# A change to a kernel

A Trainium2 kernel in Tile. Each change is traced through the code before it is run; then its result is given, and at the end why.

## The inputs

From the reference program:

~~~python
kernel_name = 'mk_adaln_d2_jaxref_r8_508d01'
~~~

The reference program's inputs, by name, type and shape:

~~~text
L0_attn_x: float32 [32, 256, 128]
L0_attn_Wq: float32 [128, 128]
L0_attn_bq: float32 [128]
L0_attn_Wk: float32 [128, 128]
L0_attn_bk: float32 [128]
L0_attn_Wv: float32 [128, 128]
L0_attn_bv: float32 [128]
L0_attn_Wo: float32 [128, 128]
L0_attn_bo: float32 [128]
L0_attn_slopes: float32 [16]
L0_ffn_router_weight: float32 [128, 16]
L0_ffn_gate_up_proj: float32 [16, 128, 128]
L0_ffn_gate_up_proj_bias: float32 [16, 128]
L0_ffn_down_proj: float32 [16, 64, 128]
L0_ffn_down_proj_bias: float32 [16, 128]
L0_c: float32 [32, 128]
L0_wmod: float32 [128, 768]
L1_attn_W_query: float32 [16, 128, 8]
L1_attn_W_key: float32 [16, 128, 8]
L1_attn_W_val: float32 [16, 128, 8]
L1_attn_W_out: float32 [16, 8, 128]
L1_ffn_router_w: float32 [16, 128]
L1_ffn_Wg: float32 [16, 128, 64]
L1_ffn_Wu: float32 [16, 128, 64]
L1_ffn_Wd: float32 [16, 64, 128]
L1_ffn_Sg: float32 [128, 256]
L1_ffn_Su: float32 [128, 256]
L1_ffn_Sd: float32 [256, 128]
L1_ffn_shared_gate_w: float32 [128, 1]
L1_c: float32 [32, 128]
L1_wmod: float32 [128, 768]
~~~

## The kernel

This version passes the check below. Parts that the changes do not touch are left out, as marked.

~~~python
import math
from contextlib import ExitStack
import concourse.bass as bass
import concourse.tile as tile
from concourse import mybir
from concourse.masks import make_identity
from concourse._compat import with_exitstack
F32 = mybir.dt.float32
U32 = mybir.dt.uint32
I32 = mybir.dt.int32
AF = mybir.ActivationFunctionType
ALU = mybir.AluOpType
AX = mybir.AxisListType
PSUM = bass.MemoryType.PSUM
B, S, D = 32, 256, 128
H, HD = 16, 8
E, FI, FS = 16, 64, 256
EPS = 1e-5
P = 128
CB = 2
CT = CB * S
NT = CT // P
NCHUNK = B // CB
NQ = S // P
G, J, R = 2, 8, 16
ST, A, W = 4, 2, 32
R_ROW, R_COL = HD, HD + 1
# ... lines 28 to 34 stand in the diff
        self.k = k
        self.first, self.end = GROUPS[k]
        self.l = self.first // NCHUNK
        self.tokens = (self.end - self.first) * CT
        self.stride = self.tokens + P
        self.rows = E * self.stride + P
        self.tiles = 2 * self.tokens // P + E
        self.batches = self.tiles // NT
HR = D + 1
H_W = D
TILES = 2 * 8 * CT // P + E
# ... lines 46 to 48 left out
def two_layers(
    ctx: ExitStack,
    tc: tile.TileContext,
    x: bass.AP,
    cT0: bass.AP,
    cT1: bass.AP,
    wmod0: bass.AP,
    wmod1: bass.AP,
    vecs: bass.AP,
    bv: bass.AP,
    sel: bass.AP,
    wq0: bass.AP,
    wk0: bass.AP,
    wv0: bass.AP,
    wo0: bass.AP,
    wr0: bass.AP,
    wg0: bass.AP,
    wu0: bass.AP,
    wd0: bass.AP,
    bd0: bass.AP,
    wq1: bass.AP,
    wk1: bass.AP,
    wv1: bass.AP,
    wo1: bass.AP,
    wr1: bass.AP,
    wg1: bass.AP,
    wu1: bass.AP,
    wd1: bass.AP,
    sg1: bass.AP,
    su1: bass.AP,
    sd1: bass.AP,
    out: bass.AP,
):
    nc = tc.nc
    scale = 1.0 / math.sqrt(HD)
    et = mybir.EngineType
    const = ctx.enter_context(tc.tile_pool(name="const", bufs=1))
    work = ctx.enter_context(tc.tile_pool(name="work", bufs=2))
    once = ctx.enter_context(tc.tile_pool(name="once", bufs=1))
    small = ctx.enter_context(tc.tile_pool(name="small", bufs=2))
    expp = ctx.enter_context(tc.tile_pool(name="expp", bufs=4))
    psc = ctx.enter_context(tc.tile_pool(name="psc", bufs=1, space=PSUM))
    ppv = ctx.enter_context(tc.tile_pool(name="ppv", bufs=1, space=PSUM))
    mm = ctx.enter_context(tc.tile_pool(name="pmm", bufs=1, space=PSUM))
    pe_ = ctx.enter_context(tc.tile_pool(name="pex", bufs=1, space=PSUM))
    dram = ctx.enter_context(tc.tile_pool(name="dram", bufs=1, space=bass.MemoryType.DRAM))
    groups = [Group(k) for k in range(len(GROUPS))]
    hs = [dram.tile([g.rows, HR], F32, tag=f"hs{g.k}", name=f"hs{g.k}") for g in groups]
    ys = [dram.tile([P * g.tiles, D], F32, tag=f"ys{g.k}", name=f"ys{g.k}") for g in groups]
    rows = [dram.tile([B, 7 * D], F32, tag=f"rows{l}", name=f"rows{l}") for l in range(2)]
    bgt = dram.tile([E, 2, FI], F32, tag="bgt", name="bgt")
    ctx.enter_context(
        tc.manual_schedule(engines={et.PE, et.Activation, et.DVE, et.Pool, et.SP})
    )
    early, behind_, late = {}, {}, {}
    def plan(at, where_, f, *args):
        where_.setdefault(at, []).append((f, args))
# ... lines 106 to 111 left out
    def loaded_at(step, name, src, shape):
        t = place_for(name, shape)
        plan(step, early, nc.sync.dma_start, t, src)
# ... lines 115 to 117 left out
    wms_ = once.tile([P, E, 2 * FI], F32, tag="wgu", name="wms").rearrange("p e n -> p (e n)")
# ... lines 119 to 127 left out
    xs.append(loaded("x1", x_rows(1), [P, NT, D]))
    for c in range(2, NCHUNK):
        xs.append(loaded_at(16 * (c - 2) - 7, f"x{c}", x_rows(c), [P, NT, D]))
    wo = [loaded_at(-9, "wo0", wo0, [P, D])]
    bvc = loaded_at(-9, "bvc", bv.rearrange("(p n) -> p n", n=1), [P, 1])
    plan(-8, early, nc.sync.dma_start, wms[0][:, 2 * D :], wmod0[:, 2 * D :])
    wr = [loaded_at(-5, "wr0", wr0, [P, E])]
    plan(-4, early, nc.sync.dma_start, cts[1], cT1)
    plan(-3, early, nc.sync.dma_start, wms[1], wmod1)
    wq.append(loaded_at(40, "wq1", wq1, [P, G * P]))
    wk.append(loaded_at(41, "wk1", wk1, [P, G * P]))
    wv.append(loaded_at(42, "wv1", wv1, [P, D]))
    wo.append(loaded_at(43, "wo1", wo1, [P, D]))
    wr1g = place_for("wr1g", [P, E + 1])
    plan(44, early, nc.sync.dma_start, wr1g[:, :E], wr1)
    wr.append(wr1g)
    sg = loaded_at(45, "sg1", sg1, [P, FS])
    su = loaded_at(46, "su1", su1, [P, FS])
    sd = loaded_at(47, "sd1", sd1, [P, 2, D])
    ident = const.tile([P, P], F32, tag="ident", name="ident")
    make_identity(nc, ident)
    mhalf = const.tile([P, NT], F32, tag="mhalf", name="mhalf")
    nc.gpsimd.memset(mhalf, -0.5)
    pos = once.tile([P, NT, FI], F32, tag="s", name="pos").rearrange("p q n -> p (q n)")
    nc.gpsimd.iota(pos, [[1, S]], base=0, channel_multiplier=0, allow_small_or_imprecise_dtypes=True)
    iota_e = const.tile([P, NT, E], F32, tag="iota_e", name="iota_e")
    vaug = [
        const.tile([P, NT, G * ST, A, W], F32, tag=f"vaug{i}", name=f"vaug{i}") for i in range(2)
    ]
    mpad = [const.tile([P, G, NQ, J, R], F32, tag=f"mpad{i}", name=f"mpad{i}") for i in range(2)]
    bqs = const.tile([P, G], F32, tag="bqs", name="bqs")
    masks = const.tile([P, A], F32, tag="masks", name="masks")
    kones = const.tile([P, A], F32, tag="kones", name="kones")
    chosen = const.tile([P, NCHUNK, NT, 2], F32, tag="chosen", name="chosen")
    rowed = const.tile([P, NCHUNK, 2, NT], F32, tag="rowed", name="rowed")
    kadd = const.tile([P, G, S], F32, tag="kadd", name="kadd")
    ones = const.tile([P, P], F32, tag="ones", name="ones")
    part = const.tile([P, 1], F32, tag="part", name="part")
    below = const.tile([P, P], F32, tag="below", name="below")
    ebase = {
        s_: const.tile([P, NT, E], F32, tag=f"ebase{s_}", name=f"ebase{s_}")
        for s_ in sorted({g.stride for g in groups})
    }
    empty = const.tile([P, HR], F32, tag="empty", name="empty")
    tile0 = const.tile([E, TILES], F32, tag="tile0", name="tile0")
    upto = const.tile([E, E], F32, tag="upto", name="upto")
    aT = const.tile([FI + 1, NT, P], F32, tag="aT", name="aT")
    def constants_1():
# ... lines 176 to 180 left out
        nc.vector.tensor_reduce(
            masks, ident.rearrange("p (j a r) -> p a j r", a=A, r=R), AX.XY, ALU.add
# ... lines 183 to 188 left out
    def constants_2():
        for i in range(2):
            nc.gpsimd.memset(vaug[i], 0.0)
            for a in range(A):
                nc.gpsimd.memset(vaug[i][:, :, :, a, a * R + HD : a * R + HD + 1], 1.0)
    def constants_3():
        nc.gpsimd.iota(part, [[0, 1]], base=0, channel_multiplier=1, allow_small_or_imprecise_dtypes=True)
        nc.gpsimd.memset(ones, 1.0)
        nc.gpsimd.iota(iota_e, [[0, NT], [1, E]], base=0, channel_multiplier=0, allow_small_or_imprecise_dtypes=True)
        nc.gpsimd.memset(empty, 0.0)
        nc.gpsimd.iota(tile0, [[P, TILES]], base=0, channel_multiplier=0, allow_small_or_imprecise_dtypes=True)
        nc.gpsimd.memset(aT[FI : FI + 1], 2.0)
        nc.vector.tensor_scalar(below, pos[:, :P], part, None, ALU.is_gt)
        for s_, t in ebase.items():
            nc.vector.tensor_scalar(t, iota_e, float(s_), None, ALU.mult)
        nc.vector.tensor_scalar(upto, pos[:E, :E], part[:E], None, ALU.is_ge)
        nc.vector.tensor_copy(wr1g[:, E : E + 1], vec[:, V_SG : V_SG + 1])
        for g in groups:
            nc.sync.dma_start(hs[g.k][E * g.stride :, :], empty)
    scattered = [[] for _ in groups]
    returned = [[] for _ in groups]
    def apart(ins, group, kept):
        tc.declare_no_dep(ins.ins, group=group, reason="rows of their own")
        tc.add_to_no_dep_group(group, ins.ins)
        kept.append(ins.ins)
    def behind(ins, kept):
        for k in kept:
            tc.add_manual_dep(
# ... lines 217 to 219 left out
                reason="reads rows of any of them",
            )
    def per_seq(t, i):
        return t[:, i * S : (i + 1) * S]
    def of_seq(t):
        return t.rearrange("p (i n) d -> p i n d", i=CB)
    def wide_row(r):
        return r.unsqueeze(2).to_broadcast([P, CB, NT // CB, D])
    def where(C):
        return divmod(C, NCHUNK)
    def group_of(C):
        return next((g for g in groups if g.first <= C < g.end), None)
    qas, kas, krs, q2s, exs, pvs, cus, ctxs = {}, {}, {}, {}, {}, {}, {}, {}
    xns, hTs, cxs, ps, routes, sts, zts = {}, {}, {}, {}, {}, {}, {}
    gbs, bcs, wogs, hrows, places, slots, yts, cnts = {}, {}, {}, {}, {}, {}, {}, {}
# ... lines 235 to 238 left out
    NU = CHUNKS * CB * G * 4
    AHEAD = 10
    other_homes = []
    def bank(n, name):
        return pe_.tile([P, CT], F32, tag=f"e{n}", name=name)
    def single(name):
        if other_homes:
            return bank(other_homes.pop(0), name)
        return mm.tile([P, CT], F32, tag="mm", name=name)
# ... lines 248 to 267 left out
    def mod_rows(l):
        def pe(p):
            nc.tensor.matmul(p[:B, : 4 * D], acts[l], wms[l][:, 2 * D : 6 * D], start=True, stop=True)
        def others(p):
            r = once.tile([P, NT, P], F32, tag="xT", name=f"r{l}")[:B]
            nc.vector.tensor_copy(r.rearrange("p k d -> p (k d)"), p[:B, : 4 * D])
            nc.vector.tensor_scalar(r[:, 2, :], r[:, 2, :], 1.0, None, ALU.add)
            t = work.tile([P, NT, D], F32, tag="yw", bufs=3, name=f"sgn{l}")[:B]
# ... lines 276 to 282 left out
            nc.sync.dma_start(rows[l][:, 2 * D : 6 * D], r.rearrange("p k d -> p (k d)"))
            if l == 0:
                nc.vector.tensor_tensor(t[:, 3, :], r[:, 0, :], bo_row[0], ALU.mult)
                nc.sync.dma_start(rows[l][:, 6 * D :], t[:, 3, :])
        return (f"rows{l}", pe, others)
    bo_row = []
    def bias_row():
        w = once.tile([P, NT, FI], F32, tag="a", name="wide")
        def before():
            nc.vector.tensor_copy(w[:, 0, :B], bvc.to_broadcast([P, B]))
            nc.vector.tensor_copy(w[:, 1, :B], vec[:, V_BO : V_BO + 1].to_broadcast([P, B]))
        def pe(p):
            nc.tensor.matmul(p[:B, :D], w[:, 0, :B], wo[0], start=True, stop=False)
            nc.tensor.matmul(p[:B, :D], w[:, 1, :B], ident, start=False, stop=True)
        def others(p):
            b_ = once.tile([P, NT, FI], F32, tag="g1", name="bop")[:B].rearrange("p q n -> p (q n)")
            nc.vector.tensor_copy(b_[:, :D], p[:B, :D])
            bo_row.append(b_[:, :D])
        return before, ("bop", pe, others)
    def expert_biases():
        def pe(p):
            nc.tensor.transpose(p[: 2 * NPAIR, :P], vec[:, V_BG : V_BG + 2 * NPAIR], ident)
        def others(p):
            b_ = once.tile([P, NT, FI], F32, tag="s", name="bts")[: 2 * NPAIR]
            b_ = b_.rearrange("p q n -> p (q n)")[:, :P]
            nc.scalar.copy(b_, p[: 2 * NPAIR, :P])
            for n in range(2):
                for a_ in range(2):
                    nc.sync.dma_start(
                        bgt.rearrange("(q a) n i -> a n q i", a=2)[a_, n],
                        b_[n * NPAIR : (n + 1) * NPAIR, a_ * FI : (a_ + 1) * FI],
                    )
        return ("bt", pe, others)
    def stats(C, ab, n):
        l, c = where(C)
        u = f"_{ab}{C}"
# ... lines 319 to 340 left out
    def norm(C, ab, n):
        l, c = where(C)
        u = f"_{ab}{C}"
        if n == 0:
            xns[C, ab] = once.tile([P, NT, D], F32, tag=f"xn{ab}", name=f"xn{u}")
# ... lines 346 to 354 left out
    def turned(xn, u):
        p = single(f"xnT{u}")
        for t in range(NT):
            nc.tensor.transpose(p[:, t * P : (t + 1) * P], xn(t), ident)
# ... lines 359 to 361 left out
    def mod_a(C):
        l, c = where(C)
        hTs[C] = once.tile([P, CT], F32, tag="hT", name=f"hT_a{C}")
# ... lines 365 to 373 left out
    def fetch_rows(C):
        l, c = where(C)
        bcs[C] = work.tile([P, CB, 3, D], F32, tag="bc", name=f"bc_{C}")
        nc.sync.dma_start(
            bcs[C].rearrange("p i k d -> p i (k d)"),
            rows[l][c * CB : (c + 1) * CB, 2 * D : 5 * D].partition_broadcast(P),
        )
        if l == 0:
            gbs[C] = once.tile([P, CB, D], F32, tag="gb", name=f"gb_{C}")
            nc.sync.dma_start(
                gbs[C], rows[l][c * CB : (c + 1) * CB, 6 * D :].partition_broadcast(P)
# ... lines 385 to 391 left out
    def gate_wo(C):
        l, c = where(C)
        wogs[C] = once.tile([P, CB, D], F32, tag="wog", name=f"wog_{C}")
        nc.gpsimd.tensor_tensor(
            wogs[C], wo[l].unsqueeze(1).to_broadcast([P, CB, D]), bcs[C][:, :, 0, :], ALU.mult
        )
    def h_rows(C):
        xn = xns[C, "b"]
        nc.gpsimd.tensor_tensor(of_seq(xn), of_seq(xn), wide_row(bcs[C][:, :, 2, :]), ALU.mult)
        hrows[C] = work.tile([P, NT, 2, HR], F32, tag="hrow", name=f"hrow_{C}")
# ... lines 402 to 407 left out
    def h_twice(C):
        if C == LAST:
            return
        nc.scalar.copy(hrows[C][:, :, 1, :D], hrows[C][:, :, 0, :D])
    def turn_b(C):
        ps["tb", C] = turned(lambda t: hrows[C][:, t, 0, :D], f"_b{C}")
    def keep_h(C):
        hTs[C, "b"] = (
            once.tile([P, CT], F32, tag="kr", name=f"hT_b{C}")
            if C == LAST - 1
            else work.tile([P, CT], F32, tag="hTb", name=f"hT_b{C}")
        )
        nc.scalar.copy(hTs[C, "b"], ps["tb", C])
    def logits(C):
# ... lines 422 to 427 left out
        routes[C] = router(lp, C)
    def route(C):
        if C != LAST:
            next(routes[C])
    everyone = []
    def router(lp, C):
# ... lines 434 to 457 left out
        else:
# ... lines 459 to 465 left out
            ex = small.tile([P, NT, E], F32, tag="exr", name=f"exr{u}")
# ... lines 467 to 470 left out
            zts[C] = small.tile([P, NT, 1], F32, tag="z", bufs=4, name=f"z{u}")
            nc.vector.tensor_scalar(zts[C], zt, 1.0, 0.25, ALU.add, ALU.mult)
            sm = small.tile([P, NT, 1], F32, tag="sm", name=f"sm{u}")
            nc.vector.tensor_reduce(sm[:, :, 0], ex, AX.X, ALU.add)
            nc.vector.reciprocal(sm, sm)
            nc.vector.tensor_tensor(val, ex, sm.to_broadcast([P, NT, E]), ALU.mult)
# ... lines 477 to 487 left out
        nc.vector.scalar_tensor_tensor(
            hrows[C][:, :, :, H_W], top[:, :, 0:2], 0.5, rs.to_broadcast([P, NT, 2]), ALU.mult, ALU.mult
        )
        oh = small.tile([P, 2, NT, E], F32, tag="oh", name=f"oh{u}")
        for n in range(2):
            nc.vector.tensor_tensor(
                oh[:, n], iota_e, ix[:, :, n : n + 1].to_broadcast([P, NT, E]), ALU.is_equal
# ... lines 495 to 497 left out
        if C == LAST:
            every = small.tile([P, NT, E], F32, tag="at", name=f"every{u}")
            for n, to in enumerate((every, both)):
                nc.vector.tensor_tensor(
                    to,
                    oh[:, n],
                    hrows[C][:, :, n, H_W : H_W + 1].to_broadcast([P, NT, E]),
# ... lines 505 to 507 left out
            everyone.append(every)
# ... lines 509 to 511 left out
        cnt = small.tile([P, NT + 1, E], F32, tag="cnt", bufs=3, name=f"cnt{u}")
# ... lines 513 to 521 left out
    def rank(C):
        if C == LAST:
# ... lines 524 to 529 left out
    def slot_1(C):
        if C == LAST:
            return
        at = small.tile([P, NT, E], F32, tag="at", name=f"at_{C}")
        nc.vector.tensor_tensor(at, ps["rk", C], ebase[group_of(C).stride], ALU.add)
        oh, _ = places[C]
        nc.gpsimd.tensor_tensor(oh, oh, at.unsqueeze(1).to_broadcast([P, 2, NT, E]), ALU.mult)
    def slot_2(C):
        if C == LAST:
            return
        oh, _ = places[C]
# ... lines 541 to 543 left out
        slots[C] = small.tile([P, 2, NT], U32, tag="slot", name=f"slot_{C}")
        nc.vector.tensor_copy(slots[C], sf)
    def scatter(C, n):
        if C == LAST:
# ... lines 548 to 550 left out
        ins = nc.gpsimd.indirect_dma_start(
            out=hs[g.k],
            out_offset=bass.IndirectOffsetOnAxis(ap=slots[C][:, k, t : t + 1], axis=0),
            in_=hrows[C][:, t, k, :],
            in_offset=None,
            bounds_check=g.rows - 1,
            oob_is_err=False,
        )
        apart(ins, f"scatter{g.k}", scattered[g.k])
    def gate_rows(C, tag="yg"):
        l, c = where(C)
        gr = once.tile([P, CB, D], F32, tag=tag, name=f"yg{C}")
        nc.sync.dma_start(
            gr, rows[l][c * CB : (c + 1) * CB, 5 * D : 6 * D].partition_broadcast(P)
# ... lines 565 to 570 left out
    def find_slots(C):
        l, c = where(C)
        oh = small.tile([P, 2, NT, E], F32, tag="oh2", bufs=1, name=f"oh2_{C}")
        for n in range(2):
            nc.vector.tensor_tensor(
                oh[:, n],
                iota_e,
                chosen[:, c, :, n : n + 1].to_broadcast([P, NT, E]),
                ALU.is_equal,
            )
        nc.vector.tensor_tensor(
            oh,
            oh,
            shifts[group_of(C).k].unsqueeze(1).unsqueeze(1).to_broadcast([P, 2, NT, E]),
# ... lines 585 to 590 left out
    def gather(C, n):
        g = group_of(C)
        k, t = divmod(n, NT)
        if n == 0:
            yts[C] = work.tile([P, NT, D], F32, tag="y", name=f"yt{C}")
        ins = nc.gpsimd.indirect_dma_start(
# ... lines 597 to 599 left out
            in_offset=bass.IndirectOffsetOnAxis(ap=gslots[C][:, k, t : t + 1], axis=0),
# ... lines 601 to 624 left out
    def proj_q(C, g):
        l, c = where(C)
        ps["q", C, g] = single(f"qp_{C}_{g}")
# ... lines 628 to 630 left out
    def keep_q(C, g):
        l, c = where(C)
        if g == 0:
            qas[C] = work.tile([P, G, CT], F32, tag="qa", name=f"qa_{C}")
        to, of = qas[C][:, g, :], ps["q", C, g]
# ... lines 636 to 639 left out
    def proj_k(C, g):
        l, c = where(C)
        ps["k", C, g] = single(f"kp_{C}_{g}")
# ... lines 643 to 645 left out
    def mask_k(C, g, of):
        for a in range(A):
# ... lines 648 to 654 left out
    def keep_k(C, g):
        l, c = where(C)
        if g == 0:
            kas[C] = work.tile([P, A, G, CT], F32, tag="ka", name=f"ka_{C}")
        of = ps["k", C, g]
# ... lines 660 to 662 left out
        krs[C, g] = once.tile([P, CT], F32, tag="kr", name=f"kr_{C}_{g}")
        nc.vector.tensor_tensor(
            krs[C, g].rearrange("p (i s) -> p i s", i=CB),
            of.rearrange("p (i s) -> p i s", i=CB),
            kadd[:, g : g + 1, :].to_broadcast([P, CB, S]),
# ... lines 668 to 680 left out
    def keep_v(C):
        for a in range(A):
            nc.scalar.copy(
                vaug[C % 2][:, :, :, a, a * R : a * R + HD],
                ps["v", C].rearrange("p t (g a d) -> p t g a d", a=A, d=HD)[:, :, :, a, :],
            )
    def copy_pv(C, i):
        cus[C, i] = once.tile([P, G, S], F32, tag="cu", name=f"cu_{C}_{i}")
        nc.scalar.copy(cus[C, i], pvs[C, i])
    def turn_pv(C, i):
        tp = mm.tile([P, NQ * G * J, R], F32, tag="mm", name=f"tp_{C}_{i}")
        for n in range(NQ):
            for g in range(G):
                m = (n * G + g) * J
                nc.tensor.transpose(
                    tp[:, m : m + J, :].rearrange("p j r -> p (j r)"),
                    cus[C, i][:, g, n * P : (n + 1) * P],
                    ident,
                )
        ps["tp", C, i] = tp
    def divide(C, i):
        tp = ps["tp", C, i]
        rec = small.tile([P, NQ * G * J, 1], F32, tag="rec", name=f"rec_{C}_{i}")
        nc.vector.reciprocal(rec, tp[:, :, HD : HD + 1])
        cx = once.tile([P, NQ * G * J, HD], F32, tag="cx", name=f"cx_{C}_{i}")
        nc.vector.tensor_tensor(cx, tp[:, :, 0:HD], rec.to_broadcast([P, NQ * G * J, HD]), ALU.mult)
        cxs[C, i] = cx
    def turn_ctx(C, i):
        ps["c", C, i] = single(f"cT_{C}_{i}")
        for n in range(NQ):
            nc.tensor.transpose(
                ps["c", C, i][:, n * P : (n + 1) * P],
                cxs[C, i][:, n * G * J : (n + 1) * G * J].rearrange("p g d -> p (g d)"),
                ident,
            )
    def keep_ctx(C, i):
        if i == 0:
            ctxs[C] = once.tile([P, CT], F32, tag="ctxT", name=f"ctxT_{C}")
        nc.scalar.copy(per_seq(ctxs[C], i), ps["c", C, i][:, :S])
# ... lines 720 to 732 left out
    def turn_max(C, i):
        pm = single(f"mT_{C}_{i}")
        for g in range(G):
            for n in range(NQ):
                nc.tensor.transpose(
                    pm[:, g * S + n * P : g * S + (n + 1) * P],
                    mpad[i][:, g, n].rearrange("p j r -> p (j r)"),
                    ident,
                )
        ps["m", C, i] = pm
    def shift_q(C, i):
        q2 = work.tile([P, G, S], F32, tag="q2", name=f"q2_{C}_{i}")
        nc.vector.tensor_tensor(
            q2,
            ps["m", C, i].rearrange("p (g s) -> p g s", g=G),
            qas[C][:, :, i * S : (i + 1) * S],
            ALU.add,
        )
        q2s[C, i] = q2
# ... lines 752 to 787 left out
    on_others_late = {
# ... lines 789 to 792 left out
        4: [(stats, 2, "a", 0), (scatter, -2, 0), (scatter, -2, 1)],
        5: [(stats, 2, "a", 1), (power, 2, "a"), (scatter, -2, 2)],
        6: [(offset, 2, "a"), (stats, -1, "b", 0), (scatter, -2, 3), (scatter, -2, 4)],
        7: [(stats, -1, "b", 1), (power, -1, "b"), (scatter, -2, 5)],
        8: [(offset, -1, "b"), (scatter, -2, 6), (scatter, -2, 7)],
# ... lines 798 to 804 left out
    def do(t, what, dc, *rest):
        C = t // 16 + dc
        if 0 <= C < CHUNKS:
            what(C, *rest)
    def pair(kind, name):
        return psc.tile([P, 2, NQ * S], F32, tag=f"sc{kind}", name=name)
    def maxima_parts(t, kind=1):
        C, i, s, a, half = unit(t)
        sc = pair(kind, f"s1_{t}")
        todo = []
        for n in range(NQ):
            for jj in range(2):
                r = slice((2 * half + jj) * W, (2 * half + jj + 1) * W)
                q0 = i * S + n * P
                todo.append(
                    (
                        sc[:, jj, n * S : (n + 1) * S],
                        qas[C][r, s, q0 : q0 + P],
                        kas[C][r, a, s, i * S : (i + 1) * S],
                    )
                )
        def after():
            to = mpad[i][:, s, :, 4 * half + a : 4 * half + a + 3 : 2, R_ROW]
            nc.vector.tensor_reduce(
                to.rearrange("p n j -> p j n"),
                sc.rearrange("p j (n s) -> p j n s", n=NQ),
# ... lines 831 to 835 left out
    def weigh_parts(t):
        C, i, s, a, half = unit(t)
        half = 1 - half
        sc = pair(0, f"s2_{t}")
        todo = []
        for n in range(NQ):
            for jj in range(2):
                r = slice((2 * half + jj) * W, (2 * half + jj + 1) * W)
                k0 = i * S + n * P
                todo.append(
                    (
                        sc[:, jj, n * S : (n + 1) * S],
# ... lines 848 to 851 left out
        def after():
            ex = expp.tile([P, 2, NQ * S], F32, tag="ex", name=f"ex_{t}")
            nc.scalar.activation(ex, sc, AF.Exp)
            exs[t] = ex
        return todo, after
    def values(t, n):
        C, i, s, a, _ = unit(t)
        if s == 0 and a == 0 and n == 0:
            pvs[C, i] = ppv.tile([P, G, S], F32, tag="pv", name=f"pv_{C}_{i}")
        for j in range(ST):
            ex = exs[t if j < 2 else t - 1]
            nc.tensor.matmul(
                pvs[C, i][j * W : (j + 1) * W, s, :],
                vaug[C % 2][:, i * NQ + n, s * ST + j, a, :],
                ex[:, j % 2, n * S : (n + 1) * S],
# ... lines 867 to 872 stand in the diff
            engines=[engine],
            min_val=0,
            max_val=top,
            skip_runtime_bounds_check_because="made on the chip from counts of tokens, within these bounds for any counts",
        )[1]
    weights = {}
    def fetch_weights(l):
        wgu = once.tile([P, E, 2 * FI], F32, tag="wgu", name=f"wgu{l}")
        wdd = once.tile([FI + 1, E, D], F32, tag="wdd", name=f"wdd{l}")
        for n, w in enumerate(((wg0, wu0), (wg1, wu1))[l]):
            nc.sync.dma_start(
                wgu[:, :, n * FI : (n + 1) * FI], w.rearrange("p (e i) -> p e i", e=E)
            )
        for n in range(2):
            nc.sync.dma_start(
                wdd[:FI].rearrange("i (q n) d -> i n q d", n=2)[:, n],
                (wd0, wd1)[l][n * FI : (n + 1) * FI].rearrange("i (q d) -> i q d", d=D),
            )
        if l == 0:
            nc.sync.dma_start(
                wdd[FI : FI + 1].rearrange("o e d -> o (e d)"), bd0.rearrange("(o e) d -> o (e d)", o=1)
            )
        weights[l] = wgu.rearrange("p e n -> p (e n)"), wdd.rearrange("p e d -> p (e d)")
    tables = {}
    def table_jobs(g):
        k = g.k
        tn = g.tiles
        begins = once.tile([1, E], I32, tag="begins", name=f"begins{k}")
        nn = once.tile([E, 1], F32, tag="nn", name=f"nn{k}")
        nt = once.tile([E, 1], F32, tag="nt", name=f"nt{k}")
        end = once.tile([E, 1], F32, tag="end", name=f"end{k}")
        rest = once.tile([E, 1], F32, tag="rest", name=f"rest{k}")
        used = once.tile([E, TILES], F32, tag="used", name=f"used{k}")
        shift = once.tile([E, 1], F32, tag="shift1", name=f"shift_{k}")
        wide_shift = once.tile([E, P], F32, tag="wshift", name=f"wshift{k}")
        row = once.tile([1, TILES], F32, tag="row", name=f"row{k}")
        table = small.tile([1, 2, TILES], I32, tag="table", name=f"table{k}")
        def count(p):
            last = cnts[g.end - 1][:, NT, :]
            nc.tensor.matmul(p[:E, 0:1], last, ones[:, 0:1], start=True, stop=True)
            nc.tensor.matmul(p[:1, P : P + E], ones[:, 0:1], last, start=True, stop=True)
        def counted(p):
            nc.vector.tensor_tensor(begins, p[:1, P : P + E], ebase[g.stride][:1, 0, :], ALU.add)
            nc.vector.tensor_copy(nn, p[:E, 0:1])
# ... lines 917 to 926 stand in the diff
        def added_up(p):
            nc.vector.tensor_copy(end, p[:E, 0:1])
            nc.vector.tensor_scalar(rest, nt, -1.0, float(g.stride), ALU.mult, ALU.add)
            nc.vector.tensor_scalar(used[:, :tn], tile0[:, :tn], end, None, ALU.is_ge)
            nc.vector.tensor_tensor(shift, end, nt, ALU.subtract)
            nc.vector.tensor_scalar(wide_shift, ones[:E, :], shift, None, ALU.mult)
        def look_up(p):
            nc.tensor.matmul(p[:1, 0:tn], ones[:E, 0:1], used[:, :tn], start=True, stop=True)
            nc.tensor.matmul(p[:1, tn : 2 * tn], rest, used[:, :tn], start=True, stop=True)
            nc.tensor.matmul(
                p[:, 2 * tn : 2 * tn + E], wide_shift, ident[:E, :E], start=True, stop=True
            )
        def looked_up(p):
            nc.vector.tensor_scalar(
                table[:, 0, :tn], p[:1, 0:tn], float(E - 1), float(P), ALU.min, ALU.mult
            )
            nc.vector.tensor_tensor(row[:, :tn], p[:1, tn : 2 * tn], tile0[:1, :tn], ALU.add)
            nc.vector.tensor_scalar(
                table[:, 1, :tn], row[:, :tn], float(E * g.stride), None, ALU.min
            )
            tables[k] = table
            shifts[k] = small.tile([P, E], F32, tag="shift", bufs=3, name=f"shift{k}")
# ... lines 949 to 954 stand in the diff
            (f"look{k}", look_up, looked_up),
        ]
# ... lines 957 to 967 stand in the diff
                behind(ins, scattered[k])
    def load_bias(g, b):
        k = g.k
        if g.l == 0:
            bgs[k, b] = once.tile([1, NT, 2 * FI], F32, tag="bg", name=f"bg{k}_{b}")
# ... lines 973 to 978 stand in the diff
        p = bank("a", f"t{k}_{b}").rearrange("p (q n) -> p q n", q=NT)
        for q in range(NT):
            nc.tensor.transpose(p[:, q, :], hl[k, b][:, q, :D], ident)
        pst[k, b] = p
    def keep_turned(g, b):
        k = g.k
        xTs[k, b] = once.tile([P, NT, P], F32, tag="xT", name=f"xT{k}_{b}")
# ... lines 986 to 992 stand in the diff
                p, ones[:1, :], bgs[k, b].rearrange("o q n -> o (q n)"), start=True, stop=False
            )
        for q in range(NT):
            nc.tensor.matmul(
                gus[k, b][:, q, :],
                xTs[k, b][:, q, :],
                weights[g.l][0][:, bass.ds(es[k, b][q], P)],
                start=(g.l == 1),
                stop=(g.l == 1 or q == NT - 1),
            )
    def act_1(g, b):
        k = g.k
        gate, upv = gus[k, b][:, :, :FI], gus[k, b][:, :, FI:]
        s = once.tile([P, NT, FI], F32, tag="s", name=f"s{k}_{b}")
        a_ = once.tile([P, NT, FI], F32, tag="a", name=f"a{k}_{b}")
        acs[k, b] = a_
        if g.l == 0:
            g1 = once.tile([P, NT, FI], F32, tag="g1", name=f"g1{k}_{b}")
            nc.vector.tensor_scalar(g1, gate, LIMIT, None, ALU.min)
            nc.vector.tensor_scalar(a_, upv, LIMIT, -LIMIT, ALU.min, ALU.max)
            mids[k, b] = s, g1
        else:
            nc.scalar.activation(s, gate, AF.Tanh, scale=0.5)
            nc.vector.scalar_tensor_tensor(a_, s, 1.0, gate, ALU.add, ALU.mult)
            nc.vector.tensor_tensor(a_, upv, a_, ALU.mult)
    def act_1b(g, b):
        if g.l == 0:
            s, g1 = mids[g.k, b]
            nc.scalar.activation(s, g1, AF.Tanh, scale=ALPHA / 2)
    def act_2(g, b):
        if g.l == 0:
            k = g.k
# ... lines 1025 to 1035 stand in the diff
    def keep_act(g, b):
        nc.scalar.copy(aT[:FI], pst["a", g.k, b][:FI])
# ... lines 1038 to 1044 stand in the diff
                aT[:kk, q, :],
                weights[g.l][1][:kk, bass.ds(es[k, b][q], P)],
                start=True,
                stop=True,
            )
    def weigh(g, b):
        k = g.k
        yws[k, b] = work.tile([P, NT, D], F32, tag="yw", bufs=3, name=f"yw{k}_{b}")
        nc.vector.tensor_tensor(
            yws[k, b], yps[k, b], hl[k, b][:, :, H_W : H_W + 1].to_broadcast([P, NT, D]), ALU.mult
        )
    def put(g, b):
        k = g.k
        ins = nc.sync.dma_start(
# ... lines 1059 to 1066 stand in the diff
        nc.sync.dma_start(t, wd1.rearrange("p (q d) -> p q d", d=D))
        sums.append(t)
    def dense_gates():
        sums.append(gate_rows(LAST, "gb"))
# ... lines 1071 to 1128 stand in the diff
        y = work.tile([P, NT, D], F32, tag="yw", bufs=3, name=f"dy{t}")[:, 0, :]
        nc.vector.tensor_tensor(y, sums[2][:, t, :], sums[1][:, t * CB // NT, :], ALU.mult)
        nc.vector.tensor_tensor(xs[c][:, t, :], y, xs[c][:, t, :], ALU.add)
        i, n = divmod(t, NT // CB)
        nc.sync.dma_start(out[c * CB + i, n * P : (n + 1) * P, :], xs[c][:, t, :])
    sas, sgr = {}, {}
    def shared_jobs(C):
        l, c = where(C)
        hT = hTs[C, "b"]
        def gate_job(n):
            def pe(p):
                nc.tensor.matmul(p, sg[:, n * P : (n + 1) * P], hT, start=True, stop=True)
            def others(p):
                sas[C, n] = a_ = work.tile([P, CT], F32, tag="sa", name=f"sa{C}_{n}")
                nc.scalar.activation(a_, p, AF.Tanh, scale=0.5)
                nc.vector.scalar_tensor_tensor(a_, a_, 1.0, p, ALU.add, ALU.mult)
            return (f"sg{C}_{n}", pe, others)
        def up_job(n):
            def pe(p):
                nc.tensor.matmul(p, su[:, n * P : (n + 1) * P], hT, start=True, stop=True)
            def others(p):
                nc.vector.tensor_tensor(sas[C, n], p, sas[C, n], ALU.mult)
                if n == 1:
                    sgr[C] = once.tile([P, CB, D], F32, tag="gb", name=f"sgr{C}")
                    nc.sync.dma_start(
                        sgr[C],
                        rows[l][c * CB : (c + 1) * CB, 5 * D : 6 * D].partition_broadcast(P),
                    )
            return (f"su{C}_{n}", pe, others)
        def down_pe(p):
            so = p.rearrange("p (t d) -> p t d", t=NT)
            for t in range(NT):
                for n in range(2):
                    nc.tensor.matmul(
                        so[:, t, :],
                        sas[C, n][:, t * P : (t + 1) * P],
                        sd[:, n, :],
# ... lines 1166 to 1168 left out
        def down_others(p):
            so = p.rearrange("p (t d) -> p t d", t=NT)
            o = work.tile([P, NT, D], F32, tag="sa", name=f"so_{C}")
# ... lines 1172 to 1177 left out
                    ALU.mult,
                    ALU.mult,
                )
            return lambda: nc.vector.tensor_tensor(xs[c], o, xs[c], ALU.add)
        return [gate_job(0), up_job(0), gate_job(1), up_job(1), (f"so{C}", down_pe, down_others)]
    done, starts = {}, {}
    free_from = 0
    for g in groups:
        base = max(16 * (g.end + 1) + (11 if g is not groups[-1] else 12), free_from)
# ... lines 1187 to 1215 stand in the diff
            assert done[g.k] < 16 * (g.first + NCHUNK - 3) + 13, (g.k, done[g.k])
    last_of_0 = max(done[g.k] for g in groups if g.l == 0)
    plan(20, early, fetch_weights, 0)
    plan(last_of_0 + 1, early, fetch_weights, 1)
    def store(C):
        nc.sync.dma_start(
            out[(C - NCHUNK) * CB : (C - NCHUNK + 1) * CB].rearrange("b (t p) f -> p (b t) f", p=P),
# ... lines 1223 to 1229 stand in the diff
        if g.l == 0:
            continue
        if at < done[g.k] + 2:
            at, left = done[g.k] + 2, 0
        for C in range(g.first, g.end):
            plan(at, behind_, find_slots, C)
            for n in range(8):
                while left == 0:
                    at += 1
                    left = ROOM[at % 16] if at < NU else (END_ROOM[at - NU] if at < NU + 12 else 3)
                left -= 1
                plan(at, behind_, gather, C, n)
            plan(at, behind_, y_gate, C)
            plan(at + 1, behind_, y_added, C)
# ... lines 1244 to 1265 stand in the diff
    first_bank = bank("a", "mod0")
    mod_columns(0, first_bank)
    for n in range(2):
        stats(0, "a", n)
    power(0, "a")
    offset(0, "a")
    keep_columns(0, first_bank)
    for n in range(2):
        norm(0, "a", n)
# ... lines 1275 to 1289 left out
    plan(-1, behind_, before_bias)
    plan(1, behind_, constants_3)
    plan(2, behind_, condition, 1)
# ... lines 1293 to 1305 left out
    for t in range(-AHEAD, END):
        place = t % 16
        m2, after2 = weigh_parts(t) if 0 <= t < NU else ([], None)
# ... lines 1309 to 1315 left out
        else:
            m1, after1 = maxima_parts(t + AHEAD) if t + AHEAD < NU else ([], None)
        for n in range(NQ):
# ... lines 1319 to 1324 left out
        for f, args in early.get(t, ()):
# ... lines 1326 to 1337 left out
        for stage in on_others_late.get(place, ()):
            if t < 0 and stage[0] is offset and t // 16 + stage[1] == 1:
                continue
            do(t, *stage)
        for f, args in behind_.get(t, ()):
            f(*args)
        if 2 <= t <= NU + 1:
            values(t // 2 * 2 - 1, t % 2)
        if place in on_pe and not (t < 0 and on_pe[place][0] is proj_v):
            do(t, *on_pe[place])
        for g in groups:
            if t == 16 * (g.end + 1) + 1:
                jobs[:0] = table_jobs(g)
        if place == 12 and NCHUNK <= t // 16 - 1 < LAST:
            jobs.extend(shared_jobs(t // 16 - 1))
        for f, args in late.get(t, ()):
            f(*args)
        if t >= 0 and jobs and (t >= NU or t % 3 == 0):
            for n in range(2 if t >= NU else 1):
# ... lines 1357 to 1363 stand in the diff
def _laid_out(d):
    import numpy as np
    f = {k: np.asarray(v) for k, v in d.items()}
    c = np.ascontiguousarray
    def heads(w):
        o = np.zeros((w.shape[0], G, J, R), np.float32)
        o[..., :HD] = w.reshape(w.shape[0], G, J, HD)
        return o.reshape(w.shape[0], G * P)
    def rows(v):
        return heads(v[None]).reshape(G, P).T
    def at(r, v):
# ... lines 1375 to 1377 left out
    def down(w):
        return c(w.reshape(NPAIR, 2 * FI, D).transpose(1, 0, 2)).reshape(P, NPAIR * D)
# ... lines 1380 to 1382 left out
    vec[:, V_BQ : V_BQ + G] = rows(f["L0_attn_bq"])
    vec[:, V_BK : V_BK + G] = rows(f["L0_attn_bk"])
    vec[:, V_SQ : V_SQ + G] = at(R_ROW, f["L0_attn_slopes"])
    vec[:, V_SK : V_SK + G] = at(R_COL, f["L0_attn_slopes"])
    vec[:, V_KONE] = at(R_ROW, np.float32(1))[:, 0]
    vec[:, V_QONE] = at(R_COL, np.float32(1))[:, 0]
# ... lines 1389 to 1393 left out
    sel = np.zeros((NPAIR, 2, FI, E), np.float32)
# ... lines 1395 to 1397 left out
    gu = f["L0_ffn_gate_up_proj"]
    return {
# ... lines 1400 to 1412 left out
        "wg0": wide(gu[:, :, ::2]),
        "wu0": wide(gu[:, :, 1::2]),
        "wd0": down(f["L0_ffn_down_proj"]),
# ... lines 1416 to 1423 left out
        "wd1": down(f["L1_ffn_Wd"]),
# ... lines 1425 to 1428 left out
def kernel(**inputs):
# ... lines 1430 to 1435 left out
    for name, a in _laid_out(inputs).items():
        arrays[f"in_{name}_dram"] = a
        args[name] = nc.dram_tensor(
            f"in_{name}_dram", a.shape, _mybir.dt.from_np(a.dtype), kind="ExternalInput"
        ).ap()
    args["out"] = nc.dram_tensor("out_0_dram", (B, S, D), F32, kind="ExternalOutput").ap()
# ... lines 1442 to 1445 left out
~~~

## The check

Each version is built for the chip and then run in the instruction-level simulator with its race detector on. The run must end, and the outputs must be finite and agree with the reference within bounds. A version can fail by a data race, a semaphore race, a deadlock, NaN or inf, wrong values, a read of memory that it has not written, or a refusal by the build. The simulator fills memory that was never written with NaN and refuses most reads of bytes that still belong to an earlier tile. Tile gives a tile its slot at its first write; tiles of one tag take their slots in the order in which the code first writes them, while other ready work may be reordered; a deadlock over slots is found when the kernel is built.

## Change 1, to the kernel above

~~~diff
--- before.py
+++ after.py
@@ -28,7 +28,7 @@
 NPAIR = E // 2
 ALPHA, LIMIT = 1.702, 7.0
 CHUNKS = 2 * NCHUNK
-GROUPS = ((0, 8), (8, 16), (16, 23), (23, 28), (28, 31))
+GROUPS = ((0, 8), (8, 16), (16, 24), (24, 29), (29, 31))
 LAST = CHUNKS - 1
 class Group:
     def __init__(self, k):
@@ -867,6 +867,7 @@
                 start=(a == 0 and n == 0),
                 stop=(a == 1 and n == NQ - 1),
             )
+    begins_at = {}
     def held(t, engine, top):
         return nc.values_load_multi_w_load_instructions(
             t,
@@ -917,10 +918,13 @@
             nc.vector.tensor_scalar(used[:, :tn], tile0[:, :tn], nn, None, ALU.is_lt)
             nc.vector.tensor_reduce(nt, used[:, :tn], AX.X, ALU.add)
             nc.vector.tensor_scalar(nt, nt, float(P), None, ALU.mult)
-            for n in range(E):
-                for v in held(begins[:, n : n + 1], et.SP, g.rows - P):
+            if g is not groups[-1]:
+                fill(0, E, et.SP, nc.sync)
+        def fill(n0, n1, engine, queue):
+            for n in range(n0, n1):
+                for v in held(begins[:, n : n + 1], engine, g.rows - P):
                     apart(
-                        nc.sync.dma_start(hs[k][bass.ds(v, P), :], empty), f"scatter{k}", scattered[k]
+                        queue.dma_start(hs[k][bass.ds(v, P), :], empty), f"scatter{k}", scattered[k]
                     )
         def add_up(p):
             nc.tensor.matmul(p[:E, 0:1], upto, nt, start=True, stop=True)
@@ -949,6 +953,9 @@
             nc.vector.tensor_tensor(
                 shifts[k], p[:, 2 * tn : 2 * tn + E], ebase[g.stride][:, 0, :], ALU.subtract
             )
+        if g is groups[-1]:
+            for n in range(E // 2):
+                plan(16 * (g.end + 1) + 3 + n, early, fill, 2 * n, 2 * n + 2, et.Activation, nc.scalar)
         return [
             (f"count{k}", count, counted),
             (f"add{k}", add_up, added_up),
@@ -957,11 +964,7 @@
     hl, es, bgs, xTs, gus, acs, yps, yws, pst, mids = {}, {}, {}, {}, {}, {}, {}, {}, {}, {}
     def load(g, b):
         k = g.k
-        if g is groups[-1] and b % 9 < 4:
-            t = expp.tile([P, 2, NQ * S], F32, tag="ex", name=f"hl{k}_{b}")
-            hl[k, b] = t.rearrange("p j n -> p (j n)")[:, : NT * HR].rearrange("p (q n) -> p q n", q=NT)
-        else:
-            hl[k, b] = work.tile([P, NT, HR], F32, tag="hl", bufs=5, name=f"hl{k}_{b}")
+        hl[k, b] = home(g, b)
         for q, v in enumerate(held(tables[k][:, 1, b * NT : (b + 1) * NT], et.SP, g.rows - P)):
             ins = nc.sync.dma_start(hl[k, b][:, q, :], hs[k][bass.ds(v, P), :])
             if b == 0 and q == 0:
@@ -973,6 +976,30 @@
             flat = bgt.rearrange("e n i -> (e n i)").rearrange("(o f) -> o f", o=1)
             for q, v in enumerate(held(tables[k][:, 0, b * NT : (b + 1) * NT], et.SP, (E - 1) * P)):
                 nc.sync.dma_start(bgs[k, b][:, q, :], flat[:, bass.ds(v, P)])
+    end_banks, homes = [], {}
+    def bank_of(g, b, usual, n, name):
+        if begins_at[g.k, b] < NU:
+            return bank(usual, name)
+        if n == 2:
+            return bank("b", name)
+        if not end_banks:
+            end_banks.append(pair(0, "end_banks"))
+        return end_banks[0][:, n, :]
+    def home(g, b):
+        m = sum(1 for k in begins_at if k < (g.k, b) and begins_at[k] >= NU)
+        if begins_at[g.k, b] < NU or m >= 10:
+            return work.tile([P, NT, HR], F32, tag="hl", bufs=5, name=f"hl{g.k}_{b}")
+        if 3 <= m < 7:
+            t = expp.tile([P, 2, NQ * S], F32, tag="ex", name=f"hl{g.k}_{b}").rearrange("p j n -> p (j n)")
+            n = 0
+        else:
+            n = m % 3 if m < 3 else m - 7
+            if n == 0:
+                homes[0] = work.tile([P, A, G, CT], F32, tag="ka", name=f"hl{g.k}_{b}").rearrange(
+                    "p a g n -> p (a g n)"
+                )
+            t = homes[0]
+        return t[:, n * NT * HR : (n + 1) * NT * HR].rearrange("p (q n) -> p q n", q=NT)
     def turn(g, b):
         k = g.k
         es[k, b] = held(tables[k][:, 0, b * NT : (b + 1) * NT], et.PE, (E - 1) * P)
@@ -986,7 +1013,7 @@
         nc.scalar.copy(xTs[k, b], pst[k, b])
     def up(g, b):
         k = g.k
-        p = bank("b" if g is groups[-1] else "a", f"gu{k}_{b}")
+        p = bank_of(g, b, "a", 2, f"gu{k}_{b}")
         gus[k, b] = p.rearrange("p (q n) -> p q n", q=NT)
         if g.l == 0:
             nc.tensor.matmul(
@@ -1025,11 +1052,9 @@
             s, g1 = mids[k, b]
             nc.vector.scalar_tensor_tensor(g1, s, 1.0, g1, ALU.add, ALU.mult)
             nc.vector.scalar_tensor_tensor(acs[k, b], acs[k, b], 1.0, g1, ALU.add, ALU.mult)
-    def other_bank(g, n, name):
-        return pair(n, name)[:, 0, :] if g is groups[-1] else bank("b", name)
     def turn_act(g, b):
         k = g.k
-        p = other_bank(g, 0, f"aT{k}_{b}").rearrange("p (q n) -> p q n", q=NT)
+        p = bank_of(g, b, "b", 0, f"aT{k}_{b}").rearrange("p (q n) -> p q n", q=NT)
         for q in range(NT):
             nc.tensor.transpose(p[:FI, q, :], acs[k, b][:, q, :], ident)
         pst["a", k, b] = p
@@ -1038,7 +1063,7 @@
     def down(g, b):
         k = g.k
         kk = FI + 1 - g.l
-        yps[k, b] = other_bank(g, 1, f"y{k}_{b}").rearrange("p (q n) -> p q n", q=NT)
+        yps[k, b] = bank_of(g, b, "b", 1, f"y{k}_{b}").rearrange("p (q n) -> p q n", q=NT)
         for q in range(NT):
             nc.tensor.matmul(
                 yps[k, b][:, q, :],
@@ -1059,8 +1084,9 @@
             ys[k][b * CT : (b + 1) * CT, :].rearrange("(q p) d -> p q d", p=P), yws[k, b]
         )
         returned[k].append(ins.ins)
-    sums, dn_ps, dn_as, dn_aT, dn_pt = [], {}, {}, {}, {}
-    UNITS = [(t, part) for t in range(NT) for part in (0, 1, 2)]
+    sums, dn_ps, dn_as, dn_aT = [], {}, {}, {}
+    UNITS = [(t, part) for t in range(NT) for part in range(5)]
+    dn_banks = []
     def pairs_weights():
         t = work.tile([P, G, CT], F32, tag="qa", name="wpairs")
         t = t.rearrange("p g (q d) -> p (g q) d", d=D)
@@ -1071,58 +1097,52 @@
         sums.append(ppv.tile([P, G, S], F32, tag="pv", name="ysum").rearrange("p g (t d) -> p (g t) d", d=D))
     def dense_up(n):
         t, part = UNITS[n]
-        dn_ps[n] = p = pair(n % 2, f"du{n}")
+        if not dn_banks:
+            dn_banks.append(pair(1, "dn_banks"))
+        dn_ps[n] = p = dn_banks[0][:, n % 2, :]
         hT = hTs[LAST, "b"][:, t * P : (t + 1) * P]
-        if part < 2:
-            for q in range(2):
-                at = (2 * part + q) * CT
-                nc.tensor.matmul(
-                    p[:, q, :], hT, weights[1][0][:, at : at + CT], start=True, stop=True
-                )
+        if part < 4:
+            w = weights[1][0][:, part * CT : (part + 1) * CT]
+            nc.tensor.matmul(p, hT, w, start=True, stop=True)
         else:
             for q, w in enumerate((sg, su)):
-                nc.tensor.matmul(p[:, 0, q * FS : (q + 1) * FS], hT, w, start=True, stop=True)
+                nc.tensor.matmul(p[:, q * FS : (q + 1) * FS], hT, w, start=True, stop=True)
     def dense_act(n):
         t, part = UNITS[n]
         p = dn_ps[n]
-        s = once.tile([P, G, S], F32, tag="cu", name=f"ds{n}").rearrange("p g s -> p (g s)")
-        a_ = work.tile([P, G, S], F32, tag="q2", name=f"da{n}").rearrange("p g s -> p (g s)")
+        s = once.tile([P, G, S], F32, tag="cu", name=f"ds{n}").rearrange("p g s -> p (g s)")[:, :FS]
+        a_ = work.tile([P, G, S], F32, tag="q2", name=f"da{n}").rearrange("p g s -> p (g s)")[:, :FS]
         dn_as[n] = a_
-        if part < 2:
-            gu = p.rearrange("p k (e n i) -> p (k e) n i", n=2, i=FI)
+        if part < 4:
+            gu = p.rearrange("p (e n i) -> p e n i", n=2, i=FI)
             gate, upv = gu[:, :, 0, :], gu[:, :, 1, :]
             s, a_ = (v.rearrange("p (e i) -> p e i", i=FI) for v in (s, a_))
-            w = everyone[0][:, t, 8 * part : 8 * part + 8].unsqueeze(2).to_broadcast([P, 8, FI])
+            w = everyone[0][:, t, 4 * part : 4 * part + 4].unsqueeze(2).to_broadcast([P, 4, FI])
         else:
-            gate, upv = p[:, 0, :FS], p[:, 0, FS:]
-            s, a_ = s[:, :FS], a_[:, :FS]
+            gate, upv = p[:, :FS], p[:, FS:]
             w = zts[LAST][:, t, :].to_broadcast([P, FS])
         nc.scalar.activation(s, gate, AF.Tanh, scale=0.5)
         nc.vector.scalar_tensor_tensor(a_, s, 1.0, gate, ALU.add, ALU.mult)
         nc.vector.tensor_tensor(a_, upv, a_, ALU.mult)
         nc.vector.tensor_tensor(a_, a_, w, ALU.mult)
     def dense_turn(n):
-        m = 4 if UNITS[n][1] < 2 else 2
-        dn_pt[n] = single(f"dt{n}")
-        for q in range(m):
+        for q in range(2):
             nc.tensor.transpose(
-                dn_pt[n][:, q * P : (q + 1) * P], dn_as[n][:, q * P : (q + 1) * P], ident
+                dn_ps[n][:, q * P : (q + 1) * P], dn_as[n][:, q * P : (q + 1) * P], ident
             )
     def dense_keep(n):
-        m = 4 if UNITS[n][1] < 2 else 2
         dn_aT[n] = once.tile([P, CT], F32, tag=("ctxT", "hT")[n % 2], name=f"dT{n}")
-        nc.scalar.copy(dn_aT[n][:, : m * P], dn_pt[n][:, : m * P])
+        nc.scalar.copy(dn_aT[n][:, : 2 * P], dn_ps[n][:, : 2 * P])
     def dense_down(n):
         t, part = UNITS[n]
-        w = sums[0][:, 4 * part : 4 * part + 4, :] if part < 2 else sd
-        m = 4 if part < 2 else 2
-        for q in range(m):
+        w = sums[0][:, 2 * part : 2 * part + 2, :] if part < 4 else sd
+        for q in range(2):
             nc.tensor.matmul(
                 sums[2][:, t, :],
                 dn_aT[n][:, q * P : (q + 1) * P],
                 w[:, q, :],
                 start=(part == 0 and q == 0),
-                stop=(part == 2 and q == m - 1),
+                stop=(part == 4 and q == 1),
             )
     def dense_add(t):
         l, c = where(LAST)
@@ -1187,29 +1207,25 @@
         if g is not groups[-1]:
             base += (1 - base) % 3
         starts[g.k] = base
-        pace, back, end_ = (1, 2, 4) if g is groups[-1] else (3, 4, 6)
+        s0 = base - 3
+        products = {}
         for b in range(g.batches):
-            s0 = base + pace * b
-            plan(s0 - ((3 if pace == 1 else 5) if b else 2), early, load, g, b)
+            s0 = base if b == 0 else s0 + 1 if s0 >= NU else s0 + 3 if s0 + 3 < NU else s0 + 5
+            begins_at[g.k, b] = s0
+            quick = s0 >= NU
+            back, end_ = (2, 4) if quick else (4, 6)
+            plan(s0 - ((3 if quick else 5) if b else 2), early, load, g, b)
             plan(s0 - 1, early, load_bias, g, b)
-            plan(s0 + back + 1, early, keep_act, g, b)
-            plan(s0 + 2, early, act_1, g, b)
-            plan(s0 + 1, early, keep_turned, g, b)
             plan(s0 + 2, behind_, act_1b, g, b)
-            plan(s0 + back, early, act_2, g, b)
-            plan(s0 + end_, early, weigh, g, b)
             plan(s0 + end_, behind_, put, g, b)
-        for b in range(g.batches + 3):
-            for f, behind_turn in ((turn, 0), (up, 1), (down, back + 1), (turn_act, back)):
-                at = base + pace * b
-                n = b
-                if pace == 1:
-                    n, at = b - behind_turn, base + b
-                else:
-                    at += behind_turn
-                if 0 <= n < g.batches:
-                    plan(at, late, f, g, n)
-        s0 = base + pace * (g.batches - 1)
+            for f, at in ((turn, 0), (up, 1), (down, back + 1), (turn_act, back)):
+                products.setdefault(s0 + at, {})[f] = b
+            for f, at in ((weigh, end_), (keep_act, back + 1), (act_2, back), (act_1, 2), (keep_turned, 1)):
+                plan(s0 + at, early, f, g, b)
+        for at, what in products.items():
+            for f in (turn, up, down, turn_act) if at >= NU else (turn_act, down, turn, up):
+                if f in what:
+                    plan(at, late, f, g, what[f])
         free_from = s0 + 3
         done[g.k] = s0 + end_
         if g.l == 0:
@@ -1223,7 +1239,7 @@
             xs[C - NCHUNK],
         )
     ROOM = (2, 2, 2, 2, 1, 1, 1, 1, 1, 1, 0, 2, 2, 2, 2, 2)
-    END_ROOM = (2, 2, 2, 1, 0, 0, 0, 0, 0, 1, 0, 2)
+    END_ROOM = (2, 2, 1, 1, 0, 0, 0, 0, 0, 1, 0, 2)
     END = 0
     at, left = 16 * (CHUNKS - 3) + 4, 0
     for g in groups:
@@ -1244,22 +1260,22 @@
             plan(at + 2, early, store, C)
             END = max(END, at + 3)
     plan(16 * LAST + 2, early, pairs_weights)
-    R0, D0 = 16 * (LAST + 1) + 13, done[groups[-1].k]
+    R0, D0 = 16 * (LAST + 1) + 13, 16 * (LAST + 1) + 14
     plan(D0 - 1, behind_, dense_gates)
     for n in range(len(UNITS) + 2):
-        if n >= 2:
-            plan(D0 + n, late, dense_down, n - 2)
-            if UNITS[n - 2][1] == 2:
-                plan(D0 + n + 1, early, dense_add, UNITS[n - 2][0])
         if n < len(UNITS):
             plan(D0 + n, late, dense_up, n)
             plan(D0 + n + 1, early, dense_act, n)
+        if n >= 2:
+            plan(D0 + n, late, dense_down, n - 2)
+            if UNITS[n - 2][1] == 4:
+                plan(D0 + n + 1, early, dense_add, UNITS[n - 2][0])
         if 1 <= n <= len(UNITS):
             plan(D0 + n, late, dense_turn, n - 1)
             plan(D0 + n + 1, early, dense_keep, n - 1)
     END = max(END, D0 + len(UNITS) + 4)
-    for at, where_ in enumerate((early, behind_, early, behind_, early, early)):
-        plan(R0 + at // 2, where_, lambda: next(routes[LAST]))
+    for at, where_ in ((0, early), (0, behind_), (1, early), (1, early), (1, behind_), (1, behind_)):
+        plan(R0 + at, where_, lambda: next(routes[LAST]))
     jobs = []
     after_job = []
     condition(0)
@@ -1357,7 +1373,13 @@
                 if n == 1 and not (jobs and name[:2] == "sg" and jobs[0][0][:2] == "su"):
                     break
                 name, pe, others = jobs.pop(0)
-                p = pair((t + n) % 2, name)[:, 0, :] if t >= NU else bank("a", name)
+                if t < NU:
+                    p = bank("a", name)
+                else:
+                    assert t < R0, (t, name)
+                    if not dn_banks:
+                        dn_banks.append(pair(1, "dn_banks"))
+                    p = dn_banks[0][:, n, :]
                 pe(p)
                 after_job.append((others, p))
     assert not jobs and not after_job
~~~

### Trace

1. The diff, hunk by hunk.
 - `GROUPS`: layer 1 becomes (16,24), (24,29), (29,31). This moves strides, table sizes and batch counts.
 - `begins_at` is a Python dict.
 - `fill`: the writes of `empty` into `hs`. For the last group they go on the Activation queue, two experts per step.
 - `home`: `hl` batches go into tags `ka`, `ex` and `hl`.
 - `bank_of`, `end_banks`: `sc0` is held as one two-bank tile, with `b` for `up`.
 - Dense part: 20 units, `dn_banks` (`sc1`), transposes written into the unit's own bank, tags `cu`, `q2`, `ctxT`, `hT`.
 - Batch schedule, `END_ROOM`, `D0`, router steps and job banks.

2. Group numbers. NU = 32·2·2·4 = 512. Tokens are 4096, 2560 and 1024 for the layer 1 groups; tiles are 80, 56 and 32; batches 20, 14 and 8. `TILES` is 2·8·512/128+16 = 80, so the largest just fits. `look_up` needs 2·80+16 = 176 columns of 512. The strides are 4224, 2688 and 1152, so `ebase` has three entries where four stood, and SBUF shrinks.

3. Schedule by hand.
 - Group 0: base 155+2 = 157, last s0 = 214, done 220, against the assert's 16·13+13 = 221.
 - Group 1: base 283, last 340, done 346 < 349.
 - Group 2: base 412, last 469, done 475.
 - Group 3: base 491+2 = 493; s0 = 493, 496, ..., 508, 511, then 511+5 = 516, 517, ..., 522 (14 batches); done 526, free_from 525.
 - Group 4: base max(524, 525) = 525; s0 = 525..532; done 536.
 Both layer 0 asserts hold.

4. Can `products.setdefault(s0 + at, {})[f] = b` lose a batch? Group 3 batch 6 (511, slow) has turn_act 515 and down 516. Batch 7 (516, quick) has up 517, turn_act 518, down 519. No function meets itself in one step, and from 516 on each moves by one. Nothing is lost.

5. Banks `a` and `b` over the change of pace.
 - Batch 6 turns into `a` at 511, is copied early at 512, runs `up` into `a` late at 512, and is read by `act_1` early at 513. Batch 7 turns into `a` at 516.
 - Batch 6 puts `down` in `b` at 516, and `weigh` reads it early at 517. Batch 7's `up` takes `b` late at 517. The reader precedes the new writer.
 - Before 512 jobs take `a` on multiples of 3, while turns fall on 1 mod 3 and ups on 2 mod 3, since 493 is 1 mod 3. From 512 jobs leave `a`.

6. Does the held `end_banks` tile get overwritten too early? In steady state turn_act(b) is late at s0+2, and keep_act reads early at s0+3, before turn_act(b+1) late at s0+3. down(b) is late at s0+3 and weigh early at s0+4. Halves n=0 and n=1 are 512 fp32 each, so separate banks. The last ordinary `sc0` pair is unit 511, and the first write to `end_banks` is at 518. `aT` and `a` are likewise read in the step that writes them, and `xT` too. Closed.

7. `dn_banks` and jobs. The last maxima pair is made at t=501 (t+10 < 512), so `sc1` is free by 512. Counting jobs from the layer 1 start, 7 remain after t=510: su1 and so of chunk 29, and five of chunk 30. Then 512 su1; 513, 514, 515 the three table jobs; 516 so29; 517 the sg/su pair; 518 the second pair; 519 so30. The assert `t < R0` (525) holds.
 Reuse of half 0 in consecutive steps needs `others` before the next `pe`. The lines around `after_job` are left out, but `add_up` reads `nt`, which `counted` writes, and consecutive job steps existed before, so the consumer must be traced first.

8. `fill`. `count` at 513 gives `counted` at 514, which writes `begins`. The fills are planned for 515..522, two experts each, from inside `table_jobs` at 513, so they lie ahead. `load` of batch 0 comes at 525−2 = 523, when `scattered[4]` holds all 16 fills and also the scatters shown (to step 520). `behind(ins, scattered[k])` covers them, and later loads issue on SP after that wait. The Trainium skill's DMA page says queues give no order and that the completion semaphore does; the manual dependency supplies it.
 Can a fill overlap a scatter, both being in one no-dep group? A fill starts at count + e·stride and has 128 rows; count ≤ 1024 and stride is 1152, so it stays in its expert's space behind the scattered rows. The Activation queue is a legal plain HWDGE issuer on the same page, and `Activation` is in `manual_schedule`.

9. `home`. Quick batches number m = 0..6 in group 3 and 7..14 in group 4.
 - m 0..2: one `ka` tile, 3·4·129 = 1548 of 2048 floats. First write is at load step 513; it takes chunk 30's slot, done by 495.
 - m 3..6: four `ex` tiles, 516 of 1024 floats, loads at 516..519. The last `values` read of `ex` is at 513.
 - m 7..9: the second `ka` tile at 523; chunk 31's last use is 511.
 - m 10..14: five `hl` slots for five batches.
 Slice indices are 0, 1, 2 in both `ka` cases, and m=0 and m=7 make the tile before others use it. Closed.

10. Dense units. `dense_up(n)` is late at 526+n in half n%2. `dense_act` reads early at 527+n, `dense_turn` overwrites columns 0..255 late at 527+n, `dense_keep` reads early at 528+n, and `dense_up(n+2)` overwrites late at 528+n. Is a turn issued while Vector still reads `upv`? The transpose consumes `dn_as[n]`, produced after those reads, and the same tile carries the dependency.
 Columns: part·512 covers four experts of 128; `everyone` uses 4·part; `sums[0]` uses pairs 2·part. The accumulation into `sums[2][:, t]` starts at part 0, q 0 and stops at part 4, q 1. The PSUM page says `first_mm` clears a bank's bits but not its data; groups for successive t are sequential, so finished sums survive.
 Part 4's two starts in one bank are each complete alone. Vector operations take one PSUM input each.

11. Early data for the dense part. Job 519 finishes with `gb` at 520, so `dense_gates` at 525 gets a free `gb`. `pv` follows values ending at 513; its evacuation lines are unprinted but belong to chunk 31's ordinary path before the router. The router still takes six steps, now at 525 and 526. `everyone[0]` and `zts[LAST]` are needed at 527. `hTs[LAST]` precedes the logits that feed step 525.
 `yw` is now shared by `weigh` (to 536) and `dense_add` (533, 538, 543, 548); each `put` is planned in the same step as its `weigh`, and `dense_add` reads its tile in the step that writes it, so no holder of one of the three slots waits for a later step's work.

12. Gathers. Group 2 starts after 477; group 3 waits for 528 and group 4 for 538 at least, after all `put`s are traced. At three per step a chunk takes over two steps, so the one `yg` slot is read by `y_added` before the next `y_gate`. `shift` with three slots reuses layer 0's entries only. `END` is at least 526+20+4 = 550, past the last dense add at 548.

13. Weighing. No fault is found in slots, bank reuse, indices or ordering. The riskiest new access is the last group's fill from the Activation queue, read by SP loads; `behind(ins, scattered[k])` at 523, after the last fill at 522, closes it. Residual doubt lies in the unprinted job loop and router stages. The forecast is a pass.

Verdict before the run: it passes the check (chance of passing: 82 in 100).

### Result

The version passed the check. It also gave the right result on a Trainium2 chip.

## Why change 1 passed

A near version deadlocked:

~~~text
DeadlockException: Deadlock detected!
Tile aT3_6_22084 (needed by I-22085, InstMatmult from kernel.py::1059) is waiting for a slot of tag 'eb' of pool 'pex' (bufs=1); all of that tag's slots are held by gu3_7_22079.
If the tiles on a line above must be live at the same time, raise bufs= for their tag or give some of them another tag.
  line 1464, in kernel: with _tile.TileContext(nc) as tc:
~~~

From that version to this one:

~~~diff
--- before.py
+++ after.py
@@ -1211,5 +1211,5 @@
         products = {}
         for b in range(g.batches):
-            s0 = base if b == 0 else s0 + 1 if s0 >= NU else s0 + 3
+            s0 = base if b == 0 else s0 + 1 if s0 >= NU else s0 + 3 if s0 + 3 < NU else s0 + 5
             begins_at[g.k, b] = s0
             quick = s0 >= NU
~~~

The easiest place to break is the pace change in group 3, where `bank_of(g, b, "b", 0, ...)` for a slow batch and `bank_of(g, b, "a", 2, ...)` for a quick batch both want tag `eb`, which has one slot.

Batch 6 starts at step 511, below `NU` = 512, so it is slow (`back` 4). Its `turn_act` takes bank `b` late in step 515.

In the near version, `s0 + 3` starts batch 7 at 514. That batch is quick, so its `up` takes bank `b`, also late in step 515. From 512 on, the order within a step is `(turn, up, down, turn_act)`, so `gu3_7` is written first. Its reader `act_1` is planned early in 516. `aT3_6` then needs the slot before that reader is written, and the message says exactly this: `aT3_6` waits for `eb`, "held by gu3_7".

The passing line, `s0 + 3 if s0 + 3 < NU else s0 + 5`, starts batch 7 at 516, so its `up` comes at 517. By then `aT3_6` (515, copied early in 516) and `y3_6` (516, read by `weigh` early in 517) are finished.

The deciding rule is the one-slot limit under `manual_schedule`: a tile cannot take the slot until the holder's accesses have finished, and the holder's reader cannot pass the work written before it on its engine, here `act_1` behind the `keep_act` that reads `aT3_6`. It comes from the message, the code's `bufs=1` and its `manual_schedule`.

The trace in hindsight. Step 5 decided it, with step 3's start times. It puts batch 6's `down` in `b` at 516, its `weigh` early at 517 and batch 7's `up` late at 517. It leaves out the 515 `turn_act` that collided in the near version, but step 4 gives that number.

Recounted, two details of step 11 are false, and neither changes its conclusion. Only `everyone[0]` is needed at 527: `zts[LAST]` is first read by `dense_act(4)`, the first unit with part 4, at 531. The copy that evacuates `pv` is printed, as `copy_pv`; only the lines that schedule it are left out. 

The recount covers tiles 80, 56 and 32; starts 493 to 511 and 516 to 522; jobs to 519; `dense_add` at 533, 538, 543 and 548; and group 2's first gather after 477.

Steps 7 and 11 rested on left-out lines: the `after_job` loop, the schedule of `copy_pv` and the router stages. The pass settles these for the simulator, and the separate chip run gave the right result.

To carry over. When a schedule changes pace and one-slot PSUM tags change roles between the slow and quick phases, list the tag's writers and last readers for the last slow and first quick batch, including the order inside a shared step.
